# A change to a kernel

A Trainium2 kernel in Tile for eight cores. Each change is traced through the code before it is run; then its result is given, and at the end why.

## The inputs

From the reference program:

~~~python
kernel_name = 'mk_audio_tower_d1_tok_audfeat768_r4_c40f69'
~~~

The reference program's inputs, by name, type and shape, before any split over the cores:

~~~text
x: bfloat16 [64, 256, 192]
L0_tok_Wq: bfloat16 [8, 16]
L0_tok_bq: bfloat16 [8]
L0_tok_Wkv: bfloat16 [16, 16]
L0_tok_bkv: bfloat16 [8]
L0_attn_Wq: bfloat16 [192, 768]
L0_attn_Wk: bfloat16 [192, 192]
L0_attn_Wv: bfloat16 [192, 192]
L0_attn_Wo: bfloat16 [768, 192]
L0_ffn_in_weight: bfloat16 [768, 192]
L0_ffn_in_bias: bfloat16 [768]
L0_ffn_out_weight: bfloat16 [768, 192]
~~~

## The kernel

This version passes the check below. Lines that stand in the diff are not repeated here, as marked.

~~~python
import numpy as np
import ml_dtypes
from concourse import mybir
import concourse.bass as bass
from concourse.libnrt import PhysicalAddress, get_dma_mask_from_physical, logical_to_physical_core_id
BF = mybir.dt.bfloat16
F32 = mybir.dt.float32
A = mybir.AluOpType
AF = mybir.ActivationFunctionType
X = mybir.AxisListType.X
N_LOC, D, T, HID = 8, 192, 128, 768
NH, NKV, HD = 12, 3, 64
ATTN_SCALE = float((HD * 4 / 12) ** (-0.5))
TOK_SCALE = float(1.0 / np.sqrt(np.float32(D)))
GN = 4
def input_shard_spec():
    return {"x": (("core_a", "core_b", "hbm"), None, None)}
def _tables():
    p = np.arange(128)
    ident = np.eye(128, dtype=np.float32)
    same = (p[:, None] // 8) == (p[None, :] // 8)
    mask = np.where(same, 0.0, -1e30).astype(np.float32)
    bd = ((p[:, None] // 16) == np.arange(8)[None, :]).astype(np.float32)
    inv = 1.0 / (10000.0 ** (np.arange(0, HD, 2, dtype=np.float32) / HD))
    fr = np.outer(np.arange(T, dtype=np.float32), inv.astype(np.float32)).astype(np.float32)
    cos, sin = np.cos(fr), np.sin(fr)
# ... lines 27 to 33 stand in the diff
    ones = np.ones((128, 1), np.float32)
    parts = [sel, bd, oh, ones, ident, mask, cq, sq, ck, sk]
    offs, o = [], 0
    for a in parts:
        offs.append((o, o + a.shape[1]))
        o += a.shape[1]
    return np.concatenate(parts, 1).astype(ml_dtypes.bfloat16), offs, offs[5][1]
PSUM_BUFS = {"mm": 4, "sc": 2}
def list_schedule(ops, slope, latency=150):
    succ, users = {k: [] for k in ops}, {k: [] for k in ops}
    for k, o in ops.items():
        for d in o[2]:
            succ[d].append(k)
        for u in o[4]:
            users[u].append(k)
    tail = {}
    for k in reversed(list(ops)):
        tail[k] = ops[k][1] + max([tail[t] + latency for t in succ[k]], default=0)
    end, free, allocs = {}, {}, {t: [] for t in PSUM_BUFS}
    todo, order = dict.fromkeys(ops), []
    while todo:
        per = {}
        for k in todo:
            eng, _, deps, alloc, _, n, _ = ops[k]
            if any(d not in end for d in deps):
                continue
            ready = max([end[d] + latency for d in deps], default=0)
            if alloc:
                al, b = allocs[alloc], PSUM_BUFS[alloc]
                if len(al) >= b:
                    old = users[al[len(al) - b]]
                    if any(u not in end for u in old):
                        continue
                    ready = max([ready] + [end[u] + latency for u in old])
            per.setdefault(eng, []).append((max(ready, free.get(eng, 0)), slope * n - tail[k], k))
        start, _, k = min(min(v) for v in per.values())
        eng, cost, _, alloc, _, _, _ = ops[k]
        end[k] = free[eng] = start + cost
        if alloc:
            allocs[alloc].append(k)
        del todo[k]
        order.append(k)
    return order
def kernel(tc, ins, outs):
    nc = tc.nc
    V, S, P, PE = nc.vector, nc.scalar, nc.gpsimd, nc.tensor
    x, out = ins["x"], outs[0]
    tab, offs, split = _tables()
    cst = nc.inline_tensor(tab, name="cst_tab")
    from contextlib import ExitStack
    with ExitStack() as es:
        cp = es.enter_context(tc.sbuf_pool(name="const", bufs=1))
        wk = es.enter_context(tc.sbuf_pool(name="work", bufs=2))
        ps = es.enter_context(tc.psum_pool(name="ps", bufs=4))
        pbig = es.enter_context(tc.psum_pool(name="pbig", bufs=2))
        def bank(shape, dt=F32):
            return ps.tile(shape, dt, name="mm", tag="mm")
        wsmall = cp.tile([24, 16], BF, name="wsmall")
        nc.sync.dma_start(out=wsmall[0:8, :], in_=ins["L0_tok_Wq"][:, :])
        nc.scalar.dma_start(out=wsmall[8:24, :], in_=ins["L0_tok_Wkv"][:, :])
        ct = cp.tile([128, split], BF, name="ct")
        nc.sync.dma_start(out=ct[:], in_=cst[:, 0:split])
# ... lines 96 to 173 stand in the diff
        def op(eng, cost, deps, alloc=None, uses=()):
            def deco(fn):
                for n in range(N_LOC):
                    nm = lambda d: d if "." in d else f"{d}.{n}"
                    ops[f"{fn.__name__}.{n}"] = (eng(n) if callable(eng) else eng,
                                                 cost(n) if callable(cost) else cost, [nm(d) for d in deps],
                                                 alloc, [nm(u) for u in uses], n, fn)
# ... lines 181 to 190 stand in the diff
            for hf in range(2):
                for c in range(2):
# ... lines 193 to 226 stand in the diff
            c_ = ctx[n]
            nmx = None
            if safe_mode[0]:
                L = bank([128, T])
                PE.matmul(L[:], lhsT=ident, rhs=mask, start=True, stop=False)
                for c in range(2):
                    PE.matmul(L[:], lhsT=c_["qT"][:, c], rhs=c_["kTt"][:, c], start=False, stop=c == 1)
                nmx = wk.tile([128, 1], BF, name="nm", bufs=2)
                V.tensor_reduce(nmx[:], L[:], X, A.max, negate=True)
            t = bank([128, T])
            PE.matmul(t[:], lhsT=ident, rhs=mask, start=True, stop=False)
            for c in range(2):
                PE.matmul(t[:], lhsT=c_["kTt"][:, c], rhs=c_["qT"][:, c], start=False,
                          stop=c == 1 and nmx is None)
# ... lines 241 to 247 stand in the diff
            ctx[n]["pT"] = t
        @op("PE", cols(193), ["pT", "ve"], "mm")
        def av(n):
# ... lines 251 to 271 stand in the diff
            ctx[n]["z"] = t
        def transpose2(src):
            tp = bank([96, 2, T], BF)
            for c in range(2):
                PE.transpose(tp[:, c], src[:, c * 96:(c + 1) * 96], ident)
            return tp
        @op("PE", cols(256), ["z"], "mm")
        def zt(n):
            ctx[n]["zt"] = transpose2(ctx[n]["z"])
        @op("V", 200, ["zt"], None, ["zt"])
        def zTe(n):
# ... lines 283 to 289 stand in the diff
                PE.matmul(t[:], lhsT=ctx[n]["zT"][:, c], rhs=wkv[:, c], start=c == 0, stop=c == 1)
            ctx[n]["kv"] = t
        @op("S", 260, ["kv"], None, ["kv"])
        def ke(n):
            t = wk.tile([128, NKV, HD], BF, name="kb", bufs=8)
            S.copy(t[:], ctx[n]["kv"][:, 0:192].rearrange("p (g d) -> p g d", g=NKV))
            ctx[n]["kb"] = t
# ... lines 297 to 303 stand in the diff
                for cc in range(2):
                    PE.matmul(t[:, c], lhsT=wq[:, cc, c * 128:(c + 1) * 128], rhs=ctx[n]["zT"][:, cc],
                              start=cc == 0, stop=cc == 1)
# ... lines 307 to 383 stand in the diff
                                  lhsT=nmh[:, par, j:j + 1].broadcast_to([128, 128]), rhs=ident,
                                  start=False, stop=j == 1)
                exp_scores(pe_t[:, :, u].rearrange("p a j k -> p a (j k)"), sp[:, :, 0:2 * T])
            ctx[n][f"pe{part}"] = pe_t
        def exps(n, part):
# ... lines 389 to 404 stand in the diff
        def e1(n):
            exps(n, 1)
        def heads_out(n, hh):
            t = bank([128, 6, 65])
            for k in range(6):
                hd = hh * 6 + k
                kvh, j, par = hd // 4, (hd % 4) // 2, hd % 2
# ... lines 412 to 435 stand in the diff
        def ot(n):
            t = bank([128, 6, T], BF)
            of = ctx[n]["osb"][:].rearrange("p a d -> p (a d)").rearrange("p (m c) -> p c m", c=6)
            for c in range(6):
                PE.transpose(t[:, c], of[:, c], ident)
# ... lines 441 to 450 stand in the diff
                PE.matmul(t[:], lhsT=ctx[n]["ot"][:, c], rhs=wo[:, c], start=c == 0, stop=c == 5)
            ctx[n]["wp"] = t
# ... lines 453 to 467 stand in the diff
            P.tensor_scalar(t[:], h2[:, n], ctx[n]["mv2"][:, 0:1], ctx[n]["rs2"][:], A.subtract, A.mult)
            ctx[n]["z2"] = t
        @op("PE", cols(256), ["z2"], "mm")
        def z2t(n):
            ctx[n]["z2t"] = transpose2(ctx[n]["z2"])
        @op("V", 200, ["z2t"], None, ["z2t"])
        def z2e(n):
            V.tensor_copy(z2T[0:96, :, n], ctx[n]["z2t"][:])
        def hidden(n0, part):
            c0, cn = ((0, 4), (4, 2))[part]
            t = pbig.tile([128, cn, 2 * T], F32, name="hp", tag="sc")
            for k in range(cn):
                c = c0 + k
                for cc in range(2):
                    PE.matmul(t[:, k], lhsT=winT[:, cc, c * 128:(c + 1) * 128], rhs=z2T[:, cc, n0:n0 + 2],
                              start=cc == 0, stop=cc == 1)
            ctx[n0][f"hp{part}"] = t
# ... lines 485 to 491 stand in the diff
            for c in range(6):
                PE.matmul(t[:], lhsT=ctx[n - n % 2]["hs"][:, c, n % 2], rhs=wout[:, c], start=c == 0, stop=c == 5)
# ... lines 494 to 508 stand in the diff
        def range_flag(_):
            r = rcp[:].rearrange("p n h -> p (n h)")
            ext = wk.tile([128, 2], F32, name="ext")
            bad = wk.tile([128, 1], BF, name="bad")
            V.tensor_reduce(ext[:, 0:1], r, X, A.max)
            V.tensor_reduce(ext[:, 1:2], r, X, A.min)
            V.tensor_scalar(ext[:, 1:2], ext[:, 1:2], 1e-30, None, A.is_lt)
            V.scalar_tensor_tensor(bad[:], ext[:, 0:1], 1e20, ext[:, 1:2], A.is_gt, A.max)
            ctx[0]["bad"] = bad
        def range_sum(_):
            t = bank([128, 1])
            PE.matmul(t[:], lhsT=ctx[0]["bad"][:].broadcast_to([128, 128]), rhs=ones, start=True, stop=True)
            ctx[0]["bads"] = t
        def range_row(_):
            V.tensor_copy(flag_row[:], ctx[0]["bads"][0:1, :].broadcast_to([1, 32]))
        ops["range_flag"] = ("V", 900, [f"n1.{n}" for n in range(N_LOC)], None, [], 0, range_flag)
        ops["range_sum"] = ("PE", 30, ["range_flag"], "mm", [], 0, range_sum)
        ops["range_row"] = ("V", 100, ["range_sum"], None, ["range_sum"], 0, range_row)
        def any_flag():
            worst = wk.tile([1, 1], F32, name="worst")
            V.tensor_reduce(worst[:], flag_all[:].rearrange("p r f -> p (r f)"), X, A.max)
# ... lines 530 to 551 stand in the diff
                               sems=len(PIECES) + with_flag) as cc:
                if with_flag:
                    cc.remote_dma_broadcast_einops(flag_all[:], flag_row[:], remote_sem=cc.sems[-1],
                                                   repeat="R p f -> S p R f")
                    cc.wait_inc(cc.sems[-1], 16, acquire=[flag_all[:]])
                for arm in tc.SwitchCoreId([mybir.EngineType.Pool, mybir.EngineType.SP], n=256):
                    rank, node = arm.logical % 8, arm.node_id_4
                    phys = [logical_to_physical_core_id(arm.logical - rank + r, node, trn_type="TRN2") for r in range(8)]
                    masks = [get_dma_mask_from_physical(p, phys[0]) for p in phys]
                    if rank:
                        pa = PhysicalAddress.from_phys(phys[0], node_id=node)
                        for i, (a, b) in enumerate(PIECES):
                            cc.remote_dma(gath[rank, a:b].rearrange("n p f -> p n f"), o_sb[:, a:b],
                                          remote_sem=cc.sems[i], pid=pa.pnc, routing_id=pa.rid,
                                          dma_engine_mask=masks[rank])
                    else:
                        cc.wait_entry_barrier(synchronizes=[gath[:]])
                        for i, (a, b) in enumerate(PIECES):
                            cc.wait_inc(cc.sems[i], sum(bin(m).count("1") for m in masks[1:]),
# ... lines 571 to 578 stand in the diff
                ops[k][6](ops[k][5])
        gather(True)
# ... lines 581 to 591 stand in the diff
~~~

## The check

Each version is built for the chip and then run in the instruction-level simulator with its race detector on. The run must end, and the outputs must be finite and agree with the reference within bounds. A version can fail by a data race, a semaphore race, a deadlock, NaN or inf, wrong values, a read of memory that it has not written, or a refusal by the build. The simulator fills memory that was never written with NaN and refuses most reads of bytes that still belong to an earlier tile. Tile gives a tile its slot at its first write; tiles of one tag take their slots in the order in which the code first writes them, while other ready work may be reordered; a deadlock over slots is found when the kernel is built.

## Change 1, to the kernel above

~~~diff
--- before.py
+++ after.py
@@ -27,7 +27,7 @@
     ck = np.concatenate([cos, cos], 1)
     sk = np.concatenate([sin, -sin], 1)
     cq = np.concatenate([ck, ck], 1).T
-    sq = np.concatenate([-sk, -sk], 1).T
+    sq = np.concatenate([sk, sk], 1).T
     sel = np.zeros((128, 24), np.float32)
     sel[:24] = np.eye(24)
     oh = (p[:, None] % 8 == np.arange(8)[None, :]).astype(np.float32)
@@ -96,78 +96,65 @@
         xs = cp.tile([128, N_LOC, 2, D], BF, name="xs")
         def load_x(a, b):
             nc.sync.dma_start(out=xs[:, a:b], in_=x[a:b].rearrange("n (h p) d -> p n h d", h=2))
+        load_x(0, 1)
         b_b = cp.tile([128, 2, 8], BF, name="b_b")
         nc.scalar.dma_start(out=b_b[:, 0], in_=ins["L0_tok_bq"][None, :].broadcast_to([128, 8]))
         nc.scalar.dma_start(out=b_b[:, 1], in_=ins["L0_tok_bkv"][None, :].broadcast_to([128, 8]))
-        load_x(0, 1)
+        S.preload_act_table_set("natural_log_exp_and_others")
         load_x(1, 2)
         load_x(2, 4)
+        wkv = cp.tile([96, 2, 384], BF, name="wkv")
+        nc.sync.dma_start(out=wkv[:, :, 0:192], in_=ins["L0_attn_Wk"][:, :].rearrange("(c p) f -> p c f", c=2))
+        nc.sync.dma_start(out=wkv[:, :, 192:384], in_=ins["L0_attn_Wv"][:, :].rearrange("(c p) f -> p c f", c=2))
         wq = cp.tile([96, 2, HID], BF, name="wq")
-        nc.scalar.dma_start(out=wq[:], in_=ins["L0_attn_Wq"][:, :].rearrange("(c p) f -> p c f", c=2))
-        wkv = cp.tile([96, 2, 384], BF, name="wkv")
-        nc.scalar.dma_start(out=wkv[:, :, 0:192], in_=ins["L0_attn_Wk"][:, :].rearrange("(c p) f -> p c f", c=2))
-        nc.scalar.dma_start(out=wkv[:, :, 192:384], in_=ins["L0_attn_Wv"][:, :].rearrange("(c p) f -> p c f", c=2))
+        nc.sync.dma_start(out=wq[:], in_=ins["L0_attn_Wq"][:, :].rearrange("(c p) f -> p c f", c=2))
         ct2 = cp.tile([128, tab.shape[1] - split], BF, name="ct2")
-        nc.scalar.dma_start(out=ct2[:], in_=cst[:, split:])
+        nc.sync.dma_start(out=ct2[:], in_=cst[:, split:])
         load_x(4, 8)
         wo = cp.tile([128, 6, D], BF, name="wo")
-        nc.scalar.dma_start(out=wo[:], in_=ins["L0_attn_Wo"][:, :].rearrange("(p c) f -> p c f", p=128))
+        nc.sync.dma_start(out=wo[:], in_=ins["L0_attn_Wo"][:, :].rearrange("(p c) f -> p c f", p=128))
         win = cp.tile([128, 6, D], BF, name="win")
-        nc.scalar.dma_start(out=win[:], in_=ins["L0_ffn_in_weight"][:, :].rearrange("(p c) f -> p c f", p=128))
+        nc.sync.dma_start(out=win[:], in_=ins["L0_ffn_in_weight"][:, :].rearrange("(p c) f -> p c f", p=128))
+        winT = cp.tile([97, 2, HID], BF, name="winT")
+        nc.sync.dma_start(out=winT[96:97, 0].rearrange("p (c f) -> p c f", c=6),
+                          in_=ins["L0_ffn_in_bias"][None, :].rearrange("o (f c) -> o c f", c=6))
         wout = cp.tile([128, 6, D], BF, name="wout")
-        nc.scalar.dma_start(out=wout[:], in_=ins["L0_ffn_out_weight"][:, :].rearrange("(p c) f -> p c f", p=128))
-        binr = cp.tile([128, 6], BF, name="binr")
-        nc.scalar.dma_start(out=binr[:], in_=ins["L0_ffn_in_bias"][:].rearrange("(p c) -> p c", p=128))
+        nc.sync.dma_start(out=wout[:], in_=ins["L0_ffn_out_weight"][:, :].rearrange("(p c) f -> p c f", p=128))
         sel, bd, oh, ones, ident, mask = [ct[:, a:b] for a, b in offs[:6]]
         cq, sq, ck, sk = [ct2[:, a - split:b - split] for a, b in offs[6:]]
         eps = cp.tile([128, 1], F32, name="eps")
         V.memset(eps[:], 1e-5)
-        S.preload_act_table_set("natural_log_exp_and_others")
         bw_ps = bank([128, 24])
         wrep = cp.tile([24, 8, 16], BF, name="wrep")
         V.tensor_copy(wrep[:], wsmall[:, :][:, None, :].broadcast_to([24, 8, 16]))
         PE.matmul(bw_ps[:], lhsT=wrep[:].rearrange("p b t -> p (b t)"), rhs=sel[0:24, :], start=True, stop=True)
         bdqk = cp.tile([128, 2, 64], BF, name="bdqk")
-        bdqv = cp.tile([128, 2, 2, 128], BF, name="bdqv")
-        P.memset(bdqv[:], 0.0)
+        bdv = cp.tile([128, 2, 128], BF, name="bdv")
+        V.memset(bdv[:], 0.0)
         bdm = bd[:, :, None].broadcast_to([128, 8, 8])
-        for j, dsts in enumerate(((bdqk[:, 0], bdqv[:, 0, 0, 0:64], bdqv[:, 0, 1, 64:128]), (bdqk[:, 1],),
-                                  (bdqv[:, 1, 0, 0:64], bdqv[:, 1, 1, 64:128]))):
+        for j, dsts in enumerate(((bdqk[:, 0],), (bdqk[:, 1],), (bdv[:, 0, 0:64], bdv[:, 1, 64:128]))):
             for dst in dsts:
                 V.scalar_tensor_tensor(dst.rearrange("p (b s) -> p b s", s=8),
                                        bw_ps[:, j * 8:(j + 1) * 8][:, None, :].broadcast_to([128, 8, 8]),
                                        TOK_SCALE if j == 0 else 1.0, bdm, A.mult, A.mult)
         bqs = cp.tile([128, 8, 8], F32, name="bqs")
         V.tensor_scalar(bqs[:], b_b[:, 0][:, None, :].broadcast_to([128, 8, 8]), TOK_SCALE, None, A.mult)
-        bcf = cp.tile([128, 2], F32, name="bcf")
-        bsel = cp.tile([128, 2, 8], F32, name="bsel")
-        V.tensor_tensor(bsel[:], b_b[:], oh[:, None, :].broadcast_to([128, 2, 8]), A.mult)
-        V.tensor_reduce(bcf[:], bsel[:], X, A.add)
-        V.tensor_scalar(bcf[:, 0:1], bcf[:, 0:1], TOK_SCALE, None, A.mult)
+        bvf = cp.tile([128, 1], F32, name="bvf")
+        bsel = cp.tile([128, 8], F32, name="bsel")
+        V.tensor_tensor(bsel[:], b_b[:, 1], oh, A.mult)
+        V.tensor_reduce(bvf[:], bsel[:], X, A.add)
         h_all = cp.tile([128, N_LOC, D], BF, name="h_all")
         h2 = cp.tile([128, N_LOC, D], BF, name="h2")
         rcp = cp.tile([128, N_LOC, NH + 1], F32, name="rcp")
-        t1 = cp.tile([128, 6, N_LOC, T], BF, name="t1")
-        t2 = cp.tile([128, 6, N_LOC, T], BF, name="t2")
-        kT = cp.tile([128, N_LOC, 2, NKV, T], BF, name="kT")
+        kT = cp.tile([128, N_LOC, NKV, T], BF, name="kT")
         va = cp.tile([128, N_LOC, NKV, 65], BF, name="va")
         V.memset(va[:, :, :, 64:65], 1.0)
         z2T = cp.tile([97, 2, N_LOC, T], BF, name="z2T")
         o_sb = cp.tile([128, N_LOC, D], BF, name="o_sb")
-        winT = cp.tile([97, 2, HID], BF, name="winT")
+        V.memset(winT[96:97, 1], 0.0)
+        V.memset(z2T[96:97], 1.0)
         mhalf = cp.tile([128, 1], F32, name="mhalf")
         P.memset(mhalf[:], -0.5)
-        def ln_stats(src):
-            st = wk.tile([128, 6], F32, name="st", bufs=4)
-            mv = wk.tile([128, 2], F32, name="mv", bufs=6)
-            V.bn_stats(st[:], src)
-            V.bn_aggr(mv[:], st[:])
-            return mv
-        def ln_transpose(z, dst, rows=96):
-            tp = bank([96, 2, T], BF)
-            for c in range(2):
-                PE.transpose(tp[:, c], z[:, c * 96:(c + 1) * 96], ident)
-            V.tensor_copy(dst, tp[:])
         ctx = [dict() for _ in range(N_LOC)]
         ops = {}
         safe_mode = [False]
@@ -181,10 +168,12 @@
                 return fn
             return deco
         def cols(c):
-            return 0.47 * c
-        @op("DMA", 600, [])
-        def xin(n):
-            pass
+            return 0.5 * c
+        X_AT = (4000, 4800, 6000, 6000, 9500, 9500, 9500, 9500)
+        for n in range(N_LOC):
+            ops[f"xin.{n}"] = (f"load x{n}", X_AT[n], [], None, [], n, lambda n: None)
+        for i, (nm, at) in enumerate((("wkv", 6700), ("wq", 7600), ("ct2", 8000), ("wo", 10500), ("win", 11500), ("wout", 12500))):
+            ops["in." + nm] = ("load " + nm, at, [], None, [], 0, lambda n: None)
         @op("PE", cols(512), ["xin"], "mm")
         def qk(n):
             t = bank([96, 2, 2, 128])
@@ -193,34 +182,39 @@
                     PE.matmul(t[:, c, hf], lhsT=xs[:, n, hf, c * 96:(c + 1) * 96],
                               rhs=bdqk[:].rearrange("p a b -> p (a b)"), start=True, stop=True)
             ctx[n]["qk"] = t[:].rearrange("p c h f -> p (c h) f")
-        @op("V", 330, ["qk"], None, ["qk"])
+        @op("V", 335, ["qk"], None, ["qk"])
         def qTe(n):
             t = wk.tile([96, 2, 128], BF, name="qT", bufs=8)
             V.tensor_tensor(t[:].rearrange("p c (h f) -> p (c h) f", h=2), ctx[n]["qk"][:, :, 0:64],
                             bqs[0:96].rearrange("p b s -> p (b s)")[:, None, :].broadcast_to([96, 4, 64]), A.add)
             ctx[n]["qT"] = t
-        @op("S", 300, ["qk"], None, ["qk"])
+        @op("S", 264, ["qk"], None, ["qk"])
         def kTe(n):
             t = wk.tile([96, 2, 128], BF, name="kTt", bufs=8)
             S.copy(t[:].rearrange("p c (h f) -> p (c h) f", h=2), ctx[n]["qk"][:, :, 64:128])
             ctx[n]["kTt"] = t
-        @op("PE", cols(768), ["xin"], "mm")
-        def qv(n):
-            t = bank([128, 2, D])
-            for w in range(2):
-                for hf in range(2):
-                    PE.matmul(t[:, w], lhsT=bdqv[:, w, hf], rhs=xs[:, n, hf], start=hf == 0, stop=hf == 1)
-            ctx[n]["qv"] = t
-        @op("S", 300, ["qv"], None, ["qv"])
+        @op("PE", cols(384), ["xin"], "mm")
+        def vp(n):
+            t = bank([128, D])
+            for hf in range(2):
+                PE.matmul(t[:], lhsT=bdv[:, hf], rhs=xs[:, n, hf], start=hf == 0, stop=hf == 1)
+            ctx[n]["vp"] = t
+        @op("S", 304, ["vp"], None, ["vp"])
         def ve(n):
             v = wk.tile([128, D + 1], BF, name="v", bufs=8)
-            S.activation(v[:, 0:D], ctx[n]["qv"][:, 1], AF.Identity, bias=bcf[:, 1:2])
+            S.activation(v[:, 0:D], ctx[n]["vp"][:], AF.Identity, bias=bvf[:])
             P.memset(v[:, D:D + 1], 1.0)
             ctx[n]["v"] = v
-        @op("S", 300, ["qv"], None, ["qv"])
+        @op("PE", cols(192), ["qTe"], "mm")
+        def qt(n):
+            t = bank([128, 2, 96], BF)
+            for c in range(2):
+                PE.transpose(t[:, c], ctx[n]["qT"][:, c], ident[0:96, 0:96])
+            ctx[n]["qt"] = t
+        @op("S", 211, ["qt"], None, ["qt"])
         def qe(n):
             q = wk.tile([128, D], BF, name="q", bufs=8)
-            S.activation(q[:], ctx[n]["qv"][:, 0], AF.Identity, bias=bcf[:, 0:1])
+            S.copy(q[:], ctx[n]["qt"][:].rearrange("p c d -> p (c d)"))
             ctx[n]["q"] = q
         @op("PE", cols(384), ["qTe", "kTe"], "mm")
         def lt(n):
@@ -241,7 +235,7 @@
             if nmx is not None:
                 PE.matmul(t[:], lhsT=nmx[:].broadcast_to([128, 128]), rhs=ident, start=False, stop=True)
             c_["lt"] = t
-        @op("S", 200, ["lt"], None, ["lt"])
+        @op("S", 158, ["lt"], None, ["lt"])
         def pT(n):
             t = wk.tile([128, T], BF, name="pT", bufs=8)
             S.activation(t[:], ctx[n]["lt"][:], AF.Exp)
@@ -251,21 +245,32 @@
             t = bank([128, D + 1])
             PE.matmul(t[:], lhsT=ctx[n]["pT"][:], rhs=ctx[n]["v"][:], start=True, stop=True)
             ctx[n]["av"] = t
-        @op("V", 580, ["av", "qe"], None, ["av"])
+        @op("V", 71, ["av"])
+        def rc(n):
+            V.reciprocal(rcp[:, n, NH:NH + 1], ctx[n]["av"][:, D:D + 1])
+        @op("V", 329, ["av", "rc", "qe"], None, ["av"])
         def h(n):
-            t = ctx[n]["av"]
-            V.reciprocal(rcp[:, n, NH:NH + 1], t[:, D:D + 1])
-            V.scalar_tensor_tensor(h_all[:, n], t[:, 0:D], rcp[:, n, NH:NH + 1], ctx[n]["q"][:], A.mult, A.add)
-        @op("V", 470, ["h"])
-        def st(n):
-            ctx[n]["mv"] = ln_stats(h_all[:, n])
-        @op("S", 380, ["st"])
-        def rs(n):
-            t = wk.tile([128, 1], F32, name="rs", bufs=8)
-            S.activation(t[:], ctx[n]["mv"][:, 1:2], AF.Ln, bias=eps[:])
-            S.activation(t[:], t[:], AF.Exp, scale=-0.5)
-            ctx[n]["rs"] = t
-        @op("P", 480, ["rs"])
+            V.scalar_tensor_tensor(h_all[:, n], ctx[n]["av"][:, 0:D], rcp[:, n, NH:NH + 1], ctx[n]["q"][:], A.mult, A.add)
+        def stats(n, key, src):
+            ctx[n][key] = wk.tile([128, 6], F32, name=key, bufs=8)
+            V.bn_stats(ctx[n][key][:], src)
+        def aggregate(n, key, st):
+            ctx[n][key] = wk.tile([128, 2], F32, name=key, bufs=8)
+            V.bn_aggr(ctx[n][key][:], ctx[n][st][:])
+        @op("V", 269, ["h"])
+        def bn(n):
+            stats(n, "st", h_all[:, n])
+        @op("V", 75, ["bn"])
+        def ag(n):
+            aggregate(n, "mv", "st")
+        @op("S", 100, ["ag"])
+        def ln(n):
+            ctx[n]["rs"] = wk.tile([128, 1], F32, name="rs", bufs=8)
+            S.activation(ctx[n]["rs"][:], ctx[n]["mv"][:, 1:2], AF.Ln, bias=eps[:])
+        @op("S", 100, ["ln"])
+        def ex(n):
+            S.activation(ctx[n]["rs"][:], ctx[n]["rs"][:], AF.Exp, scale=-0.5)
+        @op("P", 474, ["ex"])
         def z(n):
             t = wk.tile([128, D], BF, name="z", bufs=8)
             P.tensor_scalar(t[:], h_all[:, n], ctx[n]["mv"][:, 0:1], ctx[n]["rs"][:], A.subtract, A.mult)
@@ -283,7 +288,7 @@
             t = wk.tile([96, 2, T], BF, name="zT", bufs=8)
             V.tensor_copy(t[:], ctx[n]["zt"][:])
             ctx[n]["zT"] = t
-        @op("PE", cols(768), ["zTe"], "mm")
+        @op("PE", cols(768), ["zTe", "in.wkv"], "mm")
         def kv(n):
             t = bank([128, 384])
             for c in range(2):
@@ -297,7 +302,7 @@
         @op("S", 260, ["kv"], None, ["kv"])
         def vae(n):
             S.copy(va[:, n, :, 0:64], ctx[n]["kv"][:, 192:384].rearrange("p (g d) -> p g d", g=NKV))
-        @op("PE", cols(1536), ["zTe"], "sc")
+        @op("PE", cols(1536), ["zTe", "in.wq"], "sc")
         def q(n):
             t = pbig.tile([128, 6, T], F32, name="qp", tag="sc")
             for c in range(6):
@@ -307,77 +312,86 @@
             ctx[n]["qp"] = t
         @op("S", 691, ["q"], None, ["q"])
         def qb(n):
-            t = wk.tile([128, 6, T], BF, name="qb", bufs=4)
+            t = wk.tile([128, 6, T], BF, name="qb", bufs=8)
             S.copy(t[:], ctx[n]["qp"][:])
             ctx[n]["qb"] = t
-        @op("P", 950, ["ke"])
-        def k12(n):
-            kb = ctx[n]["kb"]
-            k1 = wk.tile([128, NKV, HD], BF, name="k1", bufs=8)
-            k2 = wk.tile([128, NKV, HD], BF, name="k2", bufs=8)
-            P.tensor_tensor(k1[:], kb[:], ck[:, None, :].broadcast_to([128, NKV, HD]), A.mult)
+        @op("P", 504, ["ke", "in.ct2"])
+        def k1(n):
+            t = wk.tile([128, NKV, HD], BF, name="k1", bufs=8)
+            P.tensor_tensor(t[:], ctx[n]["kb"][:], ck[:, None, :].broadcast_to([128, NKV, HD]), A.mult)
+            ctx[n]["k1"] = t
+        @op("P", 646, ["ke", "in.ct2"])
+        def k2(n):
+            t = wk.tile([128, NKV, HD], BF, name="k2", bufs=8)
             for a in range(2):
                 b = 1 - a
-                P.tensor_tensor(k2[:, :, a * 32:(a + 1) * 32], kb[:, :, b * 32:(b + 1) * 32],
+                P.tensor_tensor(t[:, :, a * 32:(a + 1) * 32], ctx[n]["kb"][:, :, b * 32:(b + 1) * 32],
                                 sk[:, None, a * 32:(a + 1) * 32].broadcast_to([128, NKV, 32]), A.mult)
-            ctx[n]["k12"] = k1, k2
-        @op("V", 420, ["k12"])
+            ctx[n]["k2"] = t
+        @op("V", 269, ["k1", "k2"])
         def kr(n):
-            k1, k2 = ctx[n]["k12"]
-            t = wk.tile([128, NKV, 160], BF, name="kr", bufs=5)
-            V.tensor_tensor(t[:, :, 0:128].rearrange("p m (c d) -> p m c d", c=2),
-                            k1[:, :, None, :].broadcast_to([128, NKV, 2, HD]),
-                            k2[:, :, None, :].broadcast_to([128, NKV, 2, HD]), A.add)
-            V.tensor_tensor(t[:, :, 128:160], k1[:, :, 0:32], k2[:, :, 0:32], A.add)
+            t = wk.tile([128, NKV, 2, HD], BF, name="kr", bufs=8)
+            V.tensor_tensor(t[:], ctx[n]["k1"][:, :, None, :].broadcast_to([128, NKV, 2, HD]),
+                            ctx[n]["k2"][:, :, None, :].broadcast_to([128, NKV, 2, HD]), A.add)
             ctx[n]["kr"] = t
-        @op("V", 503, ["qb"])
-        def qc(n):
-            V.tensor_tensor(t1[:, :, n], ctx[n]["qb"][:], cq[:, None, :].broadcast_to([128, 6, T]), A.mult)
-        @op(lambda n: "P" if n % 2 else "V", lambda n: 1590 if n % 2 else 503, ["qb"])
-        def qs(n):
-            (P if n % 2 else V).tensor_tensor(t2[:, :, n], ctx[n]["qb"][:],
-                                              sq[:, None, :].broadcast_to([128, 6, T]), A.mult)
-        @op("PE", cols(768), ["kr"], "mm")
+        @op("PE", cols(384), ["kr"], "mm")
         def kt(n):
-            t = bank([128, 2, NKV, T], BF)
-            for w in range(2):
-                for kvh in range(NKV):
-                    PE.transpose(t[:, w, kvh], ctx[n]["kr"][:, kvh, w * 32:w * 32 + 128], ident)
+            t = bank([128, NKV, T], BF)
+            for kvh in range(NKV):
+                PE.transpose(t[:, kvh], ctx[n]["kr"][:, kvh].rearrange("p c d -> p (c d)"), ident)
             ctx[n]["kt"] = t
-        @op("V", 480, ["kt"], None, ["kt"])
+        @op("V", 265, ["kt"], None, ["kt"])
         def kte(n):
             V.tensor_copy(kT[:, n], ctx[n]["kt"][:])
-        tts = (t1, t2)
+        @op("SP", 2000, ["qb"])
+        def qswap(n):
+            t = wk.tile([128, 6, T], BF, name="qsw", bufs=8)
+            for a in range(4):
+                b = a ^ 1
+                nc.sync.dma_start(out=t[a * 32:(a + 1) * 32], in_=ctx[n]["qb"][b * 32:(b + 1) * 32])
+            ctx[n]["qsw"] = t
+        for n in range(N_LOC):
+            ops[f"qland.{n}"] = (f"land {n}", 2000, [f"qswap.{n}"], None, [], n, lambda n: None)
+        @op("V", 469, ["qb", "in.ct2"])
+        def qc(n):
+            t = wk.tile([128, 6, T], BF, name="qr", bufs=8)
+            V.tensor_tensor(t[:], ctx[n]["qb"][:], cq[:, None, :].broadcast_to([128, 6, T]), A.mult)
+            ctx[n]["qr"] = t
+        @op("P", 1590, ["qland"])
+        def qs(n):
+            t = ctx[n]["qsw"]
+            P.tensor_tensor(t[:], t[:], sq[:, None, :].broadcast_to([128, 6, T]), A.mult)
+        @op("V", 469, ["qc", "qs"])
+        def qa(n):
+            t = ctx[n]["qr"]
+            V.tensor_tensor(t[:], t[:], ctx[n]["qsw"][:], A.add)
         def exp_scores(dst, src):
             S.activation(dst, src, AF.Exp, scale=ATTN_SCALE)
-        def score_mm(dst, n, kvh, w, last):
+        def score_mm(dst, n, kvh, last):
             for par in range(2):
                 r = slice(par * 64, par * 64 + 64)
-                PE.matmul(dst[:, par], lhsT=kT[r, n, w, kvh],
-                          rhs=tts[w][r, 2 * kvh:2 * kvh + 2, n], start=w == 0, stop=last)
+                PE.matmul(dst[:, par], lhsT=kT[r, n, kvh],
+                          rhs=ctx[n]["qr"][r, 2 * kvh:2 * kvh + 2].rearrange("p j t -> p (j t)"), start=True, stop=last)
         def probs(n, part):
             kvs = ((0, 1), (2,))[part]
             if not safe_mode[0]:
                 sp = pbig.tile([128, 2, 2, 2 * T], F32, name="sc", tag="sc")
                 for u, kvh in enumerate(kvs):
-                    for w in range(2):
-                        score_mm(sp[:, :, u], n, kvh, w, w == 1)
+                    score_mm(sp[:, :, u], n, kvh, True)
                 ctx[n][f"sp{part}"] = sp
                 return
-            pe_t = wk.tile([128, 2, len(kvs), 2, T], BF, name=f"pe_t{part}", bufs=4)
+            pe_t = wk.tile([128, 2, len(kvs), 2, T], BF, name=f"pe_t{part}", bufs=8)
             for u, kvh in enumerate(kvs):
                 nmh = wk.tile([128, 2, 2], BF, name="nmh")
                 mp = pbig.tile([128, 2, 512], F32, name="sc_m", tag="sc")
                 for j in range(2):
-                    for w in range(2):
-                        for par in range(2):
-                            r = slice(par * 64, par * 64 + 64)
-                            PE.matmul(mp[:, par, j * T:(j + 1) * T], lhsT=tts[w][r, 2 * kvh + j, n],
-                                      rhs=kT[r, n, w, kvh], start=w == 0, stop=w == 1)
+                    for par in range(2):
+                        r = slice(par * 64, par * 64 + 64)
+                        PE.matmul(mp[:, par, j * T:(j + 1) * T], lhsT=ctx[n]["qr"][r, 2 * kvh + j],
+                                  rhs=kT[r, n, kvh], start=True, stop=True)
                 V.tensor_reduce(nmh[:], mp[:, :, 0:2 * T].rearrange("p a (j k) -> p a j k", j=2), X, A.max, negate=True)
                 sp = pbig.tile([128, 2, 512], F32, name="sc_s", tag="sc")
-                for w in range(2):
-                    score_mm(sp[:, :, 0:2 * T], n, kvh, w, False)
+                score_mm(sp[:, :, 0:2 * T], n, kvh, False)
                 for par in range(2):
                     for j in range(2):
                         PE.matmul(sp[:, par, j * T:(j + 1) * T],
@@ -389,16 +403,16 @@
             if safe_mode[0]:
                 return
             k = 2 - part
-            pe_t = wk.tile([128, 2, k, 2, T], BF, name=f"pe_t{part}", bufs=4)
+            pe_t = wk.tile([128, 2, k, 2, T], BF, name=f"pe_t{part}", bufs=8)
             exp_scores(pe_t[:].rearrange("p a u j k -> p a u (j k)"), ctx[n][f"sp{part}"][:, :, 0:k])
             ctx[n][f"pe{part}"] = pe_t
-        @op("PE", cols(1024) + 220, ["kte", "qc", "qs"], "sc")
+        @op("PE", cols(512) + 220, ["kte", "qa"], "sc")
         def s0(n):
             probs(n, 0)
         @op("S", 904, ["s0"], None, ["s0"])
         def e0(n):
             exps(n, 0)
-        @op("PE", cols(512) + 220, ["kte", "qc", "qs"], "sc")
+        @op("PE", cols(256) + 220, ["kte", "qa"], "sc")
         def s1(n):
             probs(n, 1)
         @op("S", 478, ["s1"], None, ["s1"])
@@ -412,24 +426,30 @@
                 PE.matmul(t[:, k], lhsT=ctx[n][f"pe{kvh // 2}"][:, par, kvh % 2, j], rhs=va[:, n, kvh],
                           start=True, stop=True)
             ctx[n][f"op{hh}"] = t
+        def reciprocals(n, hh):
+            if hh == 0:
+                ctx[n]["osb"] = wk.tile([128, NH, HD], BF, name="osb", bufs=8)
+            V.reciprocal(rcp[:, n, hh * 6:hh * 6 + 6], ctx[n][f"op{hh}"][:, :, 64])
         def normalize(n, hh):
-            if hh == 0:
-                ctx[n]["osb"] = wk.tile([128, NH, HD], BF, name="osb", bufs=4)
-            t = ctx[n][f"op{hh}"]
             hs = slice(hh * 6, hh * 6 + 6)
-            V.reciprocal(rcp[:, n, hs], t[:, :, 64])
-            V.tensor_tensor(ctx[n]["osb"][:, hs], t[:, :, 0:64],
+            V.tensor_tensor(ctx[n]["osb"][:, hs], ctx[n][f"op{hh}"][:, :, 0:64],
                             rcp[:, n, hs][:, :, None].broadcast_to([128, 6, 64]), A.mult)
         @op("PE", cols(390), ["e0", "e1", "vae"], "mm")
         def o0(n):
             heads_out(n, 0)
-        @op("V", 600, ["o0"], None, ["o0"])
+        @op("V", 102, ["o0"])
+        def r0(n):
+            reciprocals(n, 0)
+        @op("V", 469, ["o0", "r0"], None, ["o0"])
         def n0(n):
             normalize(n, 0)
         @op("PE", cols(390), ["e0", "e1", "vae"], "mm")
         def o1(n):
             heads_out(n, 1)
-        @op("V", 600, ["o1", "n0"], None, ["o1"])
+        @op("V", 102, ["o1", "r0"])
+        def r1(n):
+            reciprocals(n, 1)
+        @op("V", 469, ["o1", "r1", "n0"], None, ["o1"])
         def n1(n):
             normalize(n, 1)
         @op("PE", cols(768), ["n1"], "mm")
@@ -441,10 +461,10 @@
             ctx[n]["otp"] = t
         @op("S", 691, ["ot"], None, ["ot"])
         def ote(n):
-            t = wk.tile([128, 6, T], BF, name="ot", bufs=4)
+            t = wk.tile([128, 6, T], BF, name="ot", bufs=8)
             S.copy(t[:], ctx[n]["otp"][:])
             ctx[n]["ot"] = t
-        @op("PE", cols(1152), ["ote"], "mm")
+        @op("PE", cols(1152), ["ote", "in.wo"], "mm")
         def wom(n):
             t = bank([128, D])
             for c in range(6):
@@ -453,15 +473,19 @@
         @op("V", 270, ["wom"], None, ["wom"])
         def h2e(n):
             V.tensor_tensor(h2[:, n], h_all[:, n], ctx[n]["wp"][:], A.add)
-        @op("V", 470, ["h2e"])
-        def st2(n):
-            ctx[n]["mv2"] = ln_stats(h2[:, n])
-        @op("P", 800, ["st2"])
+        @op("V", 269, ["h2e"])
+        def bn2(n):
+            stats(n, "st2", h2[:, n])
+        @op("V", 75, ["bn2"])
+        def ag2(n):
+            aggregate(n, "mv2", "st2")
+        @op("P", 175, ["ag2"])
+        def va2(n):
+            ctx[n]["rs2"] = wk.tile([128, 1], F32, name="rs2", bufs=8)
+            P.tensor_scalar(ctx[n]["rs2"][:], ctx[n]["mv2"][:, 1:2], 1e-5, None, A.add)
+        @op("P", 505, ["va2"])
         def rs2(n):
-            t = wk.tile([128, 1], F32, name="rs2", bufs=8)
-            P.tensor_scalar(t[:], ctx[n]["mv2"][:, 1:2], 1e-5, None, A.add)
-            P.tensor_tensor(t[:], t[:], mhalf[:], A.pow)
-            ctx[n]["rs2"] = t
+            P.tensor_tensor(ctx[n]["rs2"][:], ctx[n]["rs2"][:], mhalf[:], A.pow)
         @op("P", 480, ["rs2"])
         def z2(n):
             t = wk.tile([128, D], BF, name="z2", bufs=8)
@@ -485,7 +509,7 @@
         def gelus(n0, part):
             c0, cn = ((0, 4), (4, 2))[part]
             if part == 0:
-                ctx[n0]["hs"] = wk.tile([128, 6, 2, T], BF, name="hs", bufs=4)
+                ctx[n0]["hs"] = wk.tile([128, 6, 2, T], BF, name="hs", bufs=8)
             S.activation(ctx[n0]["hs"][:, c0:c0 + cn].rearrange("p c n t -> p c (n t)"), ctx[n0][f"hp{part}"][:], AF.Gelu)
         def f2(n):
             t = bank([128, D])
@@ -494,15 +518,25 @@
             ctx[n]["fp"] = t
         def oo(n):
             V.tensor_tensor(o_sb[:, n], h2[:, n], ctx[n]["fp"][:], A.add)
-        FFN = {}
+        def win_t(half):
+            t = bank([96, 6, 128], BF)
+            for c in range(6):
+                PE.transpose(t[:, c], win[:, c, half * 96:(half + 1) * 96], ident)
+            ctx[half]["wint"] = t
+        def win_e(half):
+            V.tensor_copy(winT[0:96, half], ctx[half]["wint"][:].rearrange("p c f -> p (c f)"))
+        for half in range(2):
+            ops[f"wt.{half}"] = ("PE", cols(768), ["in.win"], "mm", [], half, win_t)
+            ops[f"wte.{half}"] = ("V", 465, [f"wt.{half}"], None, [f"wt.{half}"], half, win_e)
         for p in range(0, N_LOC, 2):
-            d = [f"z2e.{p}", f"z2e.{p + 1}"] + [f"{e}.{n}" for e in ("e0", "e1") for n in range(N_LOC)]
+            d = [f"z2e.{p}", f"z2e.{p + 1}", "wte.0", "wte.1"]
+            d += [f"{e}.{n}" for e in ("e0", "e1") for n in range(N_LOC)]
             ops[f"f1a.{p}"] = ("PE", cols(2048), d, "sc", [], p, lambda n: hidden(n, 0))
             ops[f"f1b.{p}"] = ("PE", cols(1024), d, "sc", [], p, lambda n: hidden(n, 1))
             ops[f"ga.{p}"] = ("S", 904, [f"f1a.{p}"], None, [f"f1a.{p}"], p, lambda n: gelus(n, 0))
             ops[f"gb.{p}"] = ("S", 478, [f"f1b.{p}", f"ga.{p}"], None, [f"f1b.{p}"], p, lambda n: gelus(n, 1))
             for n in (p, p + 1):
-                ops[f"f2.{n}"] = ("PE", cols(1152), [f"ga.{p}", f"gb.{p}"], "mm", [], n, f2)
+                ops[f"f2.{n}"] = ("PE", cols(1152), [f"ga.{p}", f"gb.{p}", "in.wout"], "mm", [], n, f2)
                 ops[f"oo.{n}"] = ("V", 270, [f"f2.{n}"], None, [f"f2.{n}"], n, oo)
         flag_row = cp.tile([1, 32], BF, name="flag_row")
         flag_all = cp.tile([1, 8, 32], BF, name="flag_all")
@@ -530,22 +564,9 @@
             fl = cp.tile([1, 1], mybir.dt.int32, name="fl")
             V.tensor_copy(fl[:], worst[:])
             return nc.values_load(fl[0:1, 0:1], min_val=0, max_val=128)
-        def ffn_prep():
-            for half in range(2):
-                tp = bank([96, 6, 128], BF)
-                for c in range(6):
-                    PE.transpose(tp[:, c], win[:, c, half * 96:(half + 1) * 96], ident)
-                V.tensor_copy(winT[0:96, half], tp[:].rearrange("p c f -> p (c f)"))
-            bp = bank([6, 128], BF)
-            PE.transpose(bp[:], binr[:], ident)
-            brow = cp.tile([6, 128], BF, name="brow")
-            V.tensor_copy(brow[:], bp[:])
-            nc.sync.dma_start(out=winT[96:97, 0].rearrange("p (c f) -> p c f", c=6), in_=brow[:])
-            P.memset(winT[96:97, 1], 0.0)
-            P.memset(z2T[96:97], 1.0)
         dr = es.enter_context(tc.tile_pool(name="dram", bufs=1, space=bass.MemoryType.DRAM))
         gath = dr.tile([8, N_LOC, T, D], BF, name="gath", addr_space="Local")
-        PIECES = ((0, 2), (2, 4), (4, 6), (6, 8))
+        PIECES = ((0, 2), (2, 4), (4, 6), (6, 7), (7, 8))
         def gather(with_flag):
             ov = out[:, :, :].rearrange("(r n) p f -> r n (p f)", r=8)
             with tc.collective(replica_groups=[list(range(8))], shared_outs=[gath[:], flag_all[:]],
@@ -571,8 +592,7 @@
                                         acquire=[gath[:, a:b]])
                             nc.sync.dma_start(out=ov[1:8, a:b], in_=gath[1:8, a:b].rearrange("r n p f -> r n (p f)"))
             for a, b in PIECES:
-                nc.sync.dma_start(out=out[a:b].rearrange("n p f -> p n f"), in_=o_sb[:, a:b])
-        ffn_prep()
+                nc.scalar.dma_start(out=out[a:b].rearrange("n p f -> p n f"), in_=o_sb[:, a:b])
         order = list_schedule(ops, 700)
         with tc.manual_schedule():
             for k in order:
@@ -581,11 +601,12 @@
         flag = any_flag()
         with tc.If(flag != 0):
             safe_mode[0] = True
+            tail = ("f1", "f2", "ga", "gb", "oo")
             for n in range(N_LOC):
                 for k in order:
-                    if ops[k][5] == n and not k.startswith(("f", "g", "oo", "range")):
+                    if ops[k][5] == n and k.split(".")[0] not in tail + ("wt", "wte", "range_flag", "range_sum", "range_row"):
                         ops[k][6](n)
             for k in order:
-                if k.startswith(("f", "g", "oo")):
+                if k[:2] in tail:
                     ops[k][6](ops[k][5])
             gather(False)
~~~

### Trace

1. The hunks, in order.
- `sq` changes sign.
- The loads are reordered and mostly moved to `nc.sync`. `winT` [97,2,768] now gets row 96 by a DMA straight from `L0_ffn_in_bias`, and `binr` goes.
- `bdqv` becomes `bdv` [128,2,128], `bcf` becomes `bvf`, `t1` and `t2` go, `kT` loses a dimension, and two memsets move to V.
- Empty ops `in.*` are added for the scheduler, and `xin.*` get their times from `X_AT`.
- `qv` becomes `vp` (tag mm); `qt` (tag mm, bf16) transposes `qT`, and `qe` copies it.
- `h`, `st`, `rs` are split, with new tags `st` and `mv` of 8 slots.
- `k12` is split; `kr` is [128,3,2,64] and `kt` is [128,3,128].
- New `qswap` (SBUF to SBUF DMA, tag `qsw`) and `qa`; `qc` (tag `qr`) and `qs` are rewritten; scores take one matmul per row tile.
- `r0`, `r1`, `bn2`, `ag2`, `va2` are split out; several tags grow to 8 slots.
- `ffn_prep` becomes ops `wt` and `wte`.
- `PIECES` has five entries, and the local stores move to `nc.scalar`.
- The safe-mode filter is rewritten.

2. Rotary sign. Does the new q rotation match k? For k, `a=0` gives k_lo·cos + k_hi·sin and `a=1` gives k_hi·cos − k_lo·sin. In `qswap`, `b = a ^ 1` maps a=0,1,2,3 to b=1,0,3,2, so all 128 partitions of `qsw` are written and rows 0:32 hold q_hi. Rows 0:32 of the new `sq` hold sin and rows 32:64 hold −sin. After `qa`, row block 0 is q_lo·cos + q_hi·sin, the same rotation as k. The old form summed −q_lo·sin·k'_hi + q_hi·sin·k'_lo, which are the same terms.

3. `kr` holds two copies of 64 columns, so the transpose puts k' on partitions 0:64 and 64:128, matching `kT[r, n, kvh]` for both `par`. The `kt` tile is 3·128·2 = 768 bytes, inside one bank.

4. Token q by transpose. `qT[:, c]` is [96,128] with column h·64+(b s) and bias `bqs` = bq[s]·TOK_SCALE. The old `qv[:, 0]` placed half `hf` on partitions hf·64+(b s) with bias bq[p%8]·TOK_SCALE, the same element. The contraction is 96, so `ident[0:96, 0:96]` has the right size. Output runs are 96 bf16 elements at bytes 0 and 192, even and word aligned. `qe` flattens to c·96+d, the order of `x`. `bvf` is written by `V.tensor_reduce(bvf[:], bsel[:], X, A.add)` before `ve` uses it as bias.

5. Score accumulation. `sp` is [128,2,2,256] fp32, so `par` selects the bank and `u` the half. Both u=0 and u=1 now use `start=True` with `last` true. The Trainium skill, "PSUM — Partial Sum Buffer", states that a first matmul clears the bank's written-bits but not its data. Nothing accumulates onto u=0 afterwards, so its values survive for `exps`. The two row tiles write different banks, as that page requires. In safe mode `score_mm(..., False)` sets the bits of columns 0:256, and the `nmh` matmuls with `start=False` add onto those columns. The four `mp` matmuls are single groups.

6. PSUM slots. `rc`, `r0` and `r1` read mm tiles without being listed in `uses`. Could a slot be counted free too early? `h` depends on `rc`, `n0` on `r0`, and `n1` on `r1`, and those three are the listed users, so each extra reader precedes the counted one. `qt` is released by `qe`, and `wt.half` by `wte.half`. `osb` is created in `r0`, which `n0` follows.

7. Writers of `winT` and `z2T`. Rows 0:96 of `winT` come from `win_e`, and `f1a`/`f1b` list `wte.0` and `wte.1`. Row 96 of half 1 and `z2T[96:97]` come from the V memsets, which start at partition 96. With `ffn_prep` removed, each of its writes has a replacement traced ahead of `hidden`.

8. Safe-mode filter. `k.split(".")[0]` is `f1a` or `f1b`, and neither is in `tail`, which holds `f1`. For n = 0, 2, 4, 6 the first loop therefore also calls `hidden`. It reads `z2T[:, cc, n0:n0 + 2]`, written in the main pass, into an sc tile that no one reads, so the slot frees after the matmuls. The second loop matches `k[:2] == "f1"`, recomputes, and replaces `hp0`/`hp1` before `gelus`. The extra work costs time and changes no result.

9. SBUF per partition. Work pool in KiB: qT 4, kTt 4, v 3, q 3, pT 2, z 3, zT 4, kb 3, qb 12, k1 3, k2 3, kr 6, qsw 12, qr 12, pe_t0 16, pe_t1 8, osb 12, ot 12, z2 3, hs 24, total 149, plus under 2 for statistics. The const pool is about 46. The sum is near 197 KiB against about 208 usable, 11 to spare.

10. Gather. The five pieces cover 0:2, 2:4, 4:6, 6:7, 7:8 without overlap. `sems=len(PIECES) + with_flag` gives 6, with index 5 for the flag. Each piece has its own semaphore and its own `wait_inc`.

11. The new bias load:
`nc.sync.dma_start(out=winT[96:97, 0].rearrange("p (c f) -> p c f", c=6), in_=ins["L0_ffn_in_bias"][None, :].rearrange("o (f c) -> o c f", c=6))`.
The index map is right. Column c·128+f of `winT` comes from `win[f, c]`, weight row f·6+c, and the source element is f·6+c: (0,0)→0, (0,1)→6, (3,64)→387, (5,127)→767.
The source pattern is [6 × step 1][128 × step 6], so its last dimension steps 12 bytes and each contiguous run is one 2-byte element. The Trainium skill, "DMA: Bandwidth & Descriptors", says such a DMA lowers to one descriptor per element and tells authors to make the last dimension contiguous instead. That is 768 descriptors, below the per-engine limit of 65,535, so no hang follows from the count.
Every other printed DMA has a unit-step last dimension, such as `b_b` 8 elements, weights 16, 192 or 768, `qswap` 768. The removed code reached this row through a contiguous `binr` load, a PE transpose and a contiguous copy from `brow`. The new call carries no argument that admits an element-wise transfer. This operand breaks the stated authoring rule, and it is met at trace time, before any scheduling. Whether the rule is enforced as a refusal, the Trainium skill does not say.

12. Weighing. Steps 2 to 10 close on printed lines: values, writers, banks, slots and space hold. The one open item is step 11, a DMA with a strided 2-byte last dimension. It does not depend on the schedule and comes first in program order among the risks. If the build accepts it, the data it moves is correct and the version should pass, with `qswap` as the next riskiest access, closed by its four slices covering all 128 partitions. The forecast is that the build refuses the bias DMA.

Verdict before the run: the build refuses it (chance of passing: 33 in 100).

### Result

The version passed the check.

## Why change 1 passed

A near version deadlocked:

~~~text
concourse.bass_interp.DeadlockException: Deadlock detected!
Tile qr_643 (needed by I-644, InstTensorTensor from kernel.py::358) is waiting for a slot of tag 'qr' (without tag= or offset=, a tile's tag is its name) of pool 'work' (bufs=4); all of that tag's slots are held by qr_456, qr_490, qr_569, qr_613.
Tile qsw_729 (needed by I-730, InstDMACopy from kernel.py::351) is waiting for a slot of tag 'qsw' (without tag= or offset=, a tile's tag is its name) of pool 'work' (bufs=4); all of that tag's slots are held by qsw_510, qsw_562, qsw_615, qsw_675.
If the tiles on a line above must be live at the same time, raise bufs= for their tag or give some of them another tag.
[cut]
~~~

From that version to this one (the hunks that bear on the fault; 7 others are left out):

~~~diff
--- before.py
+++ after.py
@@ -346,5 +346,5 @@
         @op("SP", 2000, ["qb"])
         def qswap(n):
-            t = wk.tile([128, 6, T], BF, name="qsw", bufs=4)
+            t = wk.tile([128, 6, T], BF, name="qsw", bufs=8)
             for a in range(4):
                 b = a ^ 1
@@ -355,5 +355,5 @@
         @op("V", 469, ["qb", "in.ct2"])
         def qc(n):
-            t = wk.tile([128, 6, T], BF, name="qr", bufs=4)
+            t = wk.tile([128, 6, T], BF, name="qr", bufs=8)
             V.tensor_tensor(t[:], ctx[n]["qb"][:], cq[:, None, :].broadcast_to([128, 6, T]), A.mult)
             ctx[n]["qr"] = t
~~~

The weakest place is the slot count of the work tags `qsw` and `qr`. `list_schedule` models slots only for `PSUM_BUFS = {"mm": 4, "sc": 2}`, and its order is issued under `tc.manual_schedule()`. Nothing in it limits how many `qr` or `qsw` tiles are live. `qc` needs only `qb` and `in.ct2`, while `qa` sits behind `qswap` (2000), `qland` (2000) and `qs` (1590). A `qr` tile is freed only after `s0` and `s1`, and a `qsw` tile only after `qa`.

The deciding rule comes from the message and the code: a tile whose tag has every slot held waits for a release. With `bufs=4`, `qr_643` (I-644) and `qsw_729` (I-730) each found four holders. The message does not name the cycle. Likely the blocked `qc` stands on V ahead of work that the holders' release needs, such as `qa`, which also keeps `qsw` held. A deadlock found while building gives no program.

The lines `name="qsw", bufs=8` and `name="qr", bufs=8` match `N_LOC` = 8, so the main pass never waits for these slots. The safe pass takes one `n` at a time. Raising only these two counts was not run.

The strided bias DMA was accepted by the build; its behaviour on a chip was not run.

The trace in hindsight. Step 12 went wrong: "The forecast is that the build refuses the bias DMA". Step 11 was right that the operand departs from the advice to keep the last dimension contiguous. Step 11 also left open whether this is refused, yet step 12 forecast a refusal. The Trainium skill, "DMA: Bandwidth & Descriptors", gives a strided last dimension a cost, one descriptor per element. Step 11's own count, 768 against 65,535, and its correct index map left no printed ground for a refusal.

No step visited the SBUF slot counts as a deadlock risk. Step 6 covered PSUM only, and step 9 counted `qsw` and `qr` as space. `PSUM_BUFS` shows that the scheduler ignores work tags, and `bufs=8` against `N_LOC` closes it.

Step 8 is slightly off: the extra `hidden` follows `z2e` of `n0` in `order`, so only `n0 + 1` still holds main-pass data. The result is unread either way. Step 1 has slips that change nothing: three memsets move to V, not two (`bdv`, which replaces `bdqv`, row 96 of `winT` and row 96 of `z2T`), and the tags `st` and `mv` are not new, since `ln_stats` had them with 4 and 6 slots. The sums 149 and about 46 KiB recount correctly.

To carry over. When a hand-made issue order counts slots for only some tags, compare each new tag's `bufs` with the number of its tiles that can be live before the last reader is issued. For a DMA into a tile like this one, a strided last dimension with a descriptor count far under the limit is a cost, not by itself grounds for forecasting a refusal.
